# A change to a kernel

A Trainium2 kernel in Tile for eight cores. Each change is traced through the code before it is run; then its result is given, and at the end why.

## The inputs

From the reference program:

~~~python
kernel_name = 'mk_sandwich_d1_jaxref_r8_29403e'
_drawn_inputs = setup_float32
def setup_float32(seed: int=0):
    np.random.seed(seed)
    _w = jnp.asarray
    def _L0_attn_setup():
        import jax, jax.numpy as jnp
        import numpy as np
        import math
        B, L, D, H = (32, 64, 512, 32)
        HD = D // H
        key = jax.random.key(0)
        ks = jax.random.split(key, 9)
        s = 1.0 / math.sqrt(D)
        return {'x': jax.random.normal(ks[0], (B, L, D), jnp.float32), 'Wq': jax.random.normal(ks[1], (D, D), jnp.float32) * s, 'bq': jax.random.normal(ks[2], (D,), jnp.float32) * s, 'Wk': jax.random.normal(ks[3], (D, D), jnp.float32) * s, 'bk': jax.random.normal(ks[4], (D,), jnp.float32) * s, 'Wv': jax.random.normal(ks[5], (D, D), jnp.float32) * s, 'bv': jax.random.normal(ks[6], (D,), jnp.float32) * s, 'Wo': jax.random.normal(ks[7], (D, D), jnp.float32) * s, 'bo': jax.random.normal(ks[8], (D,), jnp.float32) * s}
    _L0_attn_in = _L0_attn_setup()
    def _L0_ffn_setup():
        import jax, jax.numpy as jnp
        import numpy as np
        THRESH_FACTOR = 0.7
        def _bitlinear(x, w, scale):
            w_abs = jnp.abs(w)
            thr = jnp.mean(w_abs) * THRESH_FACTOR
            wq = jnp.sign(w) * (w_abs > thr).astype(w.dtype)
            w_scaled = wq * scale
            return jnp.einsum('bsd,od->bso', x, w_scaled)
        key = jax.random.key(0)
        k1, k2, k3, k4 = jax.random.split(key, 4)
        dim, hidden = (512, 2048)
        x = jax.random.normal(k1, (2, 256, dim), dtype=jnp.float32)
        gate_w = jax.random.normal(k2, (hidden, dim), dtype=jnp.float32) / np.sqrt(dim)
        up_w = jax.random.normal(k3, (hidden, dim), dtype=jnp.float32) / np.sqrt(dim)
        down_w = jax.random.normal(k4, (dim, hidden), dtype=jnp.float32) / np.sqrt(hidden)
        return {'x': x, 'gate_w': gate_w, 'gate_scale': jnp.ones((hidden, 1), jnp.float32), 'up_w': up_w, 'up_scale': jnp.ones((hidden, 1), jnp.float32), 'down_w': down_w, 'down_scale': jnp.ones((dim, 1), jnp.float32)}
    _L0_ffn_in = _L0_ffn_setup()
    _d = {'L0_attn_x': _L0_attn_in['x'], 'L0_attn_Wq': _L0_attn_in['Wq'], 'L0_attn_bq': _L0_attn_in['bq'], 'L0_attn_Wk': _L0_attn_in['Wk'], 'L0_attn_bk': _L0_attn_in['bk'], 'L0_attn_Wv': _L0_attn_in['Wv'], 'L0_attn_bv': _L0_attn_in['bv'], 'L0_attn_Wo': _L0_attn_in['Wo'], 'L0_attn_bo': _L0_attn_in['bo'], 'L0_ffn_gate_w': _L0_ffn_in['gate_w'], 'L0_ffn_gate_scale': _L0_ffn_in['gate_scale'], 'L0_ffn_up_w': _L0_ffn_in['up_w'], 'L0_ffn_up_scale': _L0_ffn_in['up_scale'], 'L0_ffn_down_w': _L0_ffn_in['down_w'], 'L0_ffn_down_scale': _L0_ffn_in['down_scale']}
    _x0 = _d['L0_attn_x']
    _d['L0_attn_x'] = jax.random.normal(jax.random.fold_in(jax.random.key(0), 1), (2, 512, 512), dtype=_x0.dtype)
    del _x0
    return _d
def setup_float32(seed=0):
    import zlib
    import numpy as np
    out = dict(_drawn_inputs(seed))
    spreads = {'L0_ffn_gate_scale': (1.0, 0.2),
     'L0_ffn_up_scale': (1.0, 0.2),
     'L0_ffn_down_scale': (1.0, 0.2)}
    factors = {}
    for name, (base, spread) in spreads.items():
        noise = np.random.default_rng([zlib.crc32(name.encode()), seed]).standard_normal(out[name].shape)
        drawn = base * np.exp(spread * noise) if base else spread * noise
        out[name] = jnp.asarray(drawn.astype(out[name].dtype))
    for name, factor in factors.items():
        out[name] = (out[name] * factor).astype(out[name].dtype)
    return out
def setup_inputs():
    return {k: jnp.asarray(v).astype(jnp.bfloat16) for k, v in setup_float32(0).items()}
~~~

## The kernel

This version passes the check below. Parts that the changes do not touch are left out, as marked.

~~~python
import concourse.bass as bass
from concourse import mybir
BF = mybir.dt.bfloat16
F32 = mybir.dt.float32
I32 = mybir.dt.int32
ET = mybir.EngineType
ALU = mybir.AluOpType
ACTF = mybir.ActivationFunctionType
AX = mybir.AxisListType
RG = [list(range(8))]
ALL = ("core_a", "core_b", "hbm")
HG = ("core_b", "hbm")
BIG = -1.0e30
SAFE = 75.0
def input_shard_spec():
    return {
        "L0_attn_x": (None, ALL, None),
        "L0_attn_Wq": (HG, None), "L0_attn_bq": (HG,),
        "L0_attn_Wk": (HG, None), "L0_attn_bk": (HG,),
        "L0_attn_Wv": (HG, None), "L0_attn_bv": (HG,),
        "L0_attn_Wo": (ALL, None),
        "L0_ffn_gate_w": (ALL, None),
        "L0_ffn_up_w": (ALL, None), "L0_ffn_up_scale": (ALL, None),
        "L0_ffn_down_w": (None, ALL),
    }
def kernel(tc, ins, outs):
    nc = tc.nc
    out = outs[0]
    V, A, T, G, S = nc.vector, nc.scalar, nc.tensor, nc.gpsimd, nc.sync
# ... lines 30 to 36 left out
    ):
        man = tc.manual_schedule(engines={ET.Pool, ET.SP, ET.PE, ET.Activation, ET.DVE})
        man.__enter__()
        x = sb.tile([128, 512], BF, name="x")
        S.dma_start(out=x[:], in_=ins["L0_attn_x"].rearrange("b t d -> (b t) d"))
        A.preload_act_table_set("natural_log_exp_and_others")
        wqkv = sb.tile([128, 3, 512], BF, name="wqkv")
        for i, n in enumerate(("Wk", "Wq", "Wv")):
            S.dma_start(out=wqkv[:, i, :], in_=ins["L0_attn_" + n][:, :])
        gw = sb.tile([128, 2, 512], BF, name="gw")
        S.dma_start(out=gw[:], in_=ins["L0_ffn_gate_w"].rearrange("(t p) d -> p t d", p=128))
        uw = sb.tile([128, 2, 512], BF, name="uw")
        S.dma_start(out=uw[:], in_=ins["L0_ffn_up_w"].rearrange("(t p) d -> p t d", p=128))
        dw = sb.tile([128, 4, 256], BF, name="dw")
        S.dma_start(out=dw[:], in_=ins["L0_ffn_down_w"].rearrange("(t p) d -> p t d", p=128))
        vecs = cp.tile([128, 1], BF, name="vecs")
        with nc.allow_non_contiguous_dma("small vector"):
            S.dma_start(out=vecs[:, 0:1], in_=ins["L0_attn_bq"].rearrange("(p o) -> p o", o=1))
        bvr = cp.tile([1, 128], BF, name="bvr")
        S.dma_start(out=bvr[:], in_=ins["L0_attn_bv"].rearrange("(o d) -> o d", o=1))
        wo = sb.tile([64, 512], BF, name="wo")
        S.dma_start(out=wo[:], in_=ins["L0_attn_Wo"][:, :])
        gsr = cp.tile([16, 128], BF, name="gsr")
        S.dma_start(out=gsr[:], in_=ins["L0_ffn_gate_scale"].rearrange("(r p) o -> r (p o)", p=128))
        usb = cp.tile([128, 2], BF, name="usb")
        with nc.allow_non_contiguous_dma("small vector"):
            S.dma_start(out=usb[:], in_=ins["L0_ffn_up_scale"].rearrange("(t p) o -> p (t o)", p=128))
        scd = cp.tile([128, 512], BF, name="scd")
        S.dma_start(out=scd[:], in_=ins["L0_ffn_down_scale"].rearrange("h o -> (o h)").partition_broadcast(128))
        bor = cp.tile([1, 512], BF, name="bor")
        S.dma_start(out=bor[:], in_=ins["L0_attn_bo"].rearrange("(o d) -> o d", o=1))
        xh = []
        for h in range(2):
            t = sb.tile([64, 512], BF, name="xh%d" % h)
            for b in range(2):
                S.dma_start(out=t[32 * b:32 * b + 32, :], in_=ins["L0_attn_x"][b, 32 * h:32 * h + 32, :])
            xh.append(t)
        idn = cp.tile([128, 128], BF, name="idn")
        G.memset(idn[:], 1.0)
        G.affine_select(out=idn[:], in_=idn[:], compare_op=ALU.is_equal, fill=0.0, base=0,
                        pattern=[[-1, 128]], channel_multiplier=1)
        maskq = cp.tile([128, 128], BF, name="maskq")
        G.memset(maskq[:], 0.0)
        G.affine_select(out=maskq[:], in_=maskq[:], compare_op=ALU.is_ge, fill=BIG, base=0,
                        pattern=[[-1, 128]], channel_multiplier=1)
        maskk = cp.tile([128, 128], BF, name="maskk")
        G.memset(maskk[:], 0.0)
        G.affine_select(out=maskk[:], in_=maskk[:], compare_op=ALU.is_ge, fill=BIG, base=0,
                        pattern=[[1, 128]], channel_multiplier=-1)
        epst = cp.tile([128, 1], F32, name="epst")
        V.memset(epst[:], 1e-5)
        nhalf = cp.tile([128, 1], F32, name="nhalf")
        V.memset(nhalf[:], -0.5)
        onesf = cp.tile([128, 128], F32, name="onesf")
        V.memset(onesf[:], 1.0 / (2048 * 512))
        ones = cp.tile([128, 128], BF, name="ones")
        V.memset(ones[:], 1.0)
        sl = sb.tile([128, 2, 2, 256], BF, name="sl")
        V.memset(sl[:], 0.0)
        dpat = cp.tile([128, 2, 32], BF, name="dpat")
# ... lines 97 to 99 left out
        vz = sb.tile([128, 4, 4, 2, 32], BF, name="vz")
        V.memset(vz[:], 0.0)
        xg = sb.tile([128, 4, 8, 64], BF, name="xg")
        ms_all = sb.tile([128, 8, 3], F32, name="ms_all")
        og = [sb.tile([128, 8, 32], BF, name="og%d" % h) for h in range(2)]
        wgu = [[sb.tile([128, 8, 4, 128], BF, name="wgu%d%d" % (t, g)) for g in range(2)] for t in range(2)]
        wdn = [sb.tile([128, 8, 512], BF, name="wdn%d" % t) for t in range(2)]
        wot = sb.tile([128, 8, 4, 64], BF, name="wot")
        fin = [sb.tile([128, 8, 256], BF, name="fin%d" % h) for h in range(2)]
# ... lines 109 to 112 left out
        sem = list(cc.sems)
        def gather(dst, src):
            n = dst
            nd = len(src.shape) - 1
            ax = " ".join("abc"[:nd])
            s = sem.pop()
            if nd > 1:
                dst = dst.rearrange("p r %s -> p r (%s)" % (ax, ax))
                src = src.rearrange("p %s -> p (%s)" % (ax, ax))
            cc.remote_dma_broadcast_einops(dst, src, remote_sem=s, repeat="R p f -> S p R f")
            cc.wait_inc(s, 16, acquire=[n])
        dm = cp.tile([128, 2, 8, 64], BF, name="dm")
# ... lines 125 to 129 left out
        def stats(src, nm):
            st = wk.tile([src.shape[0], 6], F32, name=nm + "st")
            V.bn_stats(out=st[:], in_=src)
            mv = wk.tile([src.shape[0], 2], F32, name=nm + "mv")
            V.bn_aggr(out=mv[:], in_=st[:])
            return mv
        mv = stats(x[:], "l1")
        pm = cp.tile([128, 2], F32, name="pm")
        V.reduce_sum(out=pm[:], in_=idn[:].rearrange("p (j a d) -> p a j d", j=4, a=2), axis=AX.XY)
        pmq = cp.tile([128, 2], F32, name="pmq")
        V.tensor_scalar(out=pmq[:], in0=pm[:], scalar1=0.25, scalar2=None, op0=ALU.mult)
        hself = cp.tile([128, 8], F32, name="hself")
        V.reduce_sum(out=hself[:], in_=idn[:].rearrange("p (h d) -> p h d", h=8), axis=AX.X)
        hsel = cp.tile([128, 8], BF, name="hsel")
        V.tensor_copy(out=hsel[:], in_=hself[:])
        lnv = wk.tile([128, 1], F32, name="lnv")
        A.activation(out=lnv[:], in_=mv[:, 1:2], func=ACTF.Ln, bias=epst[:])
        rs1 = wk.tile([128, 1], F32, name="rs1")
        A.activation(out=rs1[:], in_=lnv[:], func=ACTF.Exp, scale=-0.5)
        xn = sb.tile([128, 512], BF, name="xn")
        V.tensor_scalar(out=xn[:], in0=x[:], scalar1=mv[:, 0:1], scalar2=rs1[:], op0=ALU.subtract, op1=ALU.mult)
        wT = sb.tile([128, 3, 4, 128], BF, name="wT")
        def w_transpose(i, cpy):
            tq = ps_m.tile([128, 4, 128], BF, name="tq", tag="m")
            for k in range(4):
                T.transpose(tq[:, k, :], wqkv[:, i, 128 * k:128 * k + 128], idn[:])
            cpy(out=wT[:, i, :, :], in_=tq[:])
        def warm(n, w=512):
            wm = ps_m.tile([128, 512], F32, name="wm", tag="m")
            for _ in range(n):
                T.matmul(wm[:, 0:w], lhsT=idn[:], rhs=wT[:, 0].rearrange("p k c -> p (k c)")[:, 0:w],
                         start=True, stop=True)
        w_transpose(0, A.copy)
        xnt = sb.tile([128, 8, 4, 64], BF, name="xnt")
        tps = [ps_s.tile([128, 3 if i == 0 else 1, 128], BF, name="tp%d" % i, tag="s") for i in range(2)]
# ... lines 165 to 173 left out
        msum = sb.tile([128, 3], F32, name="msum")
        for i, w in enumerate((gw, uw)):
            junk = wk.tile([128, 1024], BF, name="junk")
            A.activation(out=junk[:], in_=w[:].rearrange("p a b -> p (a b)"), func=ACTF.Abs,
                         accum_out=msum[:, i:i + 1])
        V.tensor_reduce(out=msum[:, 2:3], in_=dw[:].rearrange("p a b -> p (a b)"), axis=AX.X, op=ALU.add,
                        apply_absolute_value=True)
# ... lines 181 to 183 left out
        raw = [sb.tile([128, 2, 4, 128], BF, name="raw%d" % t) for t in range(3)]
        def raw_gu(t, cpy):
            tr = ps_s.tile([128, 2, 4, 128], BF, name="tr", tag="s")
            for g, w in enumerate((gw, uw)):
                for k in range(4):
                    T.transpose(tr[:, g, k, :], w[:, t, 128 * k:128 * k + 128], idn[:])
            cpy(out=raw[t][:], in_=tr[:])
        raw_gu(0, V.tensor_copy)
        raw_gu(1, V.tensor_copy)
        wot_s = sb.tile([128, 4, 64], BF, name="wot_s")
        tw = ps_m.tile([128, 4, 64], BF, name="tw", tag="m")
        for k in range(4):
            T.transpose(tw[:, k, :], wo[:, 128 * k:128 * k + 128], idn[0:64, 0:64])
        A.copy(out=wot_s[:], in_=tw[:])
        gather(wot[:], wot_s[:])
        bqf = cp.tile([128, 1], F32, name="bqf")
        V.tensor_copy(out=bqf[:], in_=vecs[:])
        usf = cp.tile([128, 2], F32, name="usf")
        V.tensor_copy(out=usf[:], in_=usb[:])
        pms = ps_s.tile([128, 24], F32, name="pms", tag="s")
        T.matmul(pms[:], lhsT=onesf[:], rhs=ms_all[:].rearrange("p r c -> p (r c)"), start=True, stop=True)
        tg = ps_m.tile([128, 16], BF, name="tg", tag="m")
        T.transpose(tg[:], gsr[:], idn[0:16, 0:16])
        gsc = cp.tile([128, 16], F32, name="gsc")
        A.copy(out=gsc[:], in_=tg[:])
        mean = sb.tile([128, 3], F32, name="mean")
        V.reduce_sum(out=mean[:], in_=pms[:].rearrange("p (r c) -> p c r", r=8), axis=AX.X)
        thr = sb.tile([128, 2, 3], F32, name="thr")
# ... lines 212 to 214 left out
        def ternary_ops(t, i):
            dst = sb.tile([128, 512], BF, name="tern%d%d" % (t, i))
            src = (raw[t][:, i] if i < 2 else raw[2][:, t]).rearrange("p k c -> p (k c)")
            gt = sb.tile([128, 512], BF, name="gt%d%d" % (t, i))
            lt = sb.tile([128, 512], BF, name="lt%d%d" % (t, i))
            hi, lo = thr[:, 0, i:i + 1], thr[:, 1, i:i + 1]
            if i < 2:
                return dst, [
                    lambda: V.tensor_scalar(out=gt[:], in0=src, scalar1=hi, scalar2=None, op0=ALU.is_gt),
                    lambda: V.tensor_scalar(out=lt[:], in0=src, scalar1=lo, scalar2=None, op0=ALU.is_lt),
                    lambda: V.tensor_tensor(out=dst[:], in0=gt[:], in1=lt[:], op=ALU.subtract)]
            us = usf[:, t:t + 1]
            return dst, [
                lambda: V.tensor_scalar(out=gt[:], in0=src, scalar1=hi, scalar2=us, op0=ALU.is_gt, op1=ALU.mult),
                lambda: V.tensor_scalar(out=lt[:], in0=src, scalar1=lo, scalar2=us, op0=ALU.is_lt, op1=ALU.mult),
                lambda: V.tensor_tensor(out=gt[:], in0=gt[:], in1=lt[:], op=ALU.subtract),
                lambda: V.tensor_tensor(out=dst[:], in0=gt[:], in1=scd[:], op=ALU.mult)]
        w_c00, ops = ternary_ops(0, 0)
        for f in ops:
            f()
        qz = sb.tile([128, 2, 512], BF, name="qz")
        qT = sb.tile([128, 512], BF, name="qT")
        kT = sb.tile([128, 512], BF, name="kT")
        sq = sb.tile([128, 2, 512], BF, name="sq")
        pk = [ps_o.tile([128, 256], F32, name="pk%d" % i, tag="po%d" % i) for i in range(2)]
        pq = [ps_m.tile([128, 256], F32, name="pq%d" % i, tag="m") for i in range(2)]
# ... lines 241 to 244 left out
        A.copy(out=kT[:, 0:256], in_=pk[0][:])
        V.tensor_copy(out=kT[:, 256:512], in_=pk[1][:])
        V.tensor_tensor(out=sq[:, 1, :], in0=kT[:], in1=kT[:], op=ALU.mult)
# ... lines 248 to 251 left out
        A.activation(out=qT[:, 0:256], in_=pq[0][:], func=ACTF.Identity, bias=bqf[:])
        V.tensor_scalar(out=qT[:, 256:512], in0=pq[1][:], scalar1=bqf[:], scalar2=None, op0=ALU.add)
        A.activation(out=sq[:, 0, 0:256], in_=pq[0][:], func=ACTF.Square, bias=bqf[:])
        V.tensor_tensor(out=sq[:, 0, 256:512], in0=qT[:, 256:512], in1=qT[:, 256:512], op=ALU.mult)
        for a in range(2):
            V.tensor_scalar(out=qz[:, a, :], in0=qT[:], scalar1=pmq[:, a:a + 1], scalar2=None, op0=ALU.mult)
        pv = ps_s.tile([128, 4, 128], F32, name="pv", tag="s")
        def v_proj(ts):
            for t in ts:
                for k in range(4):
                    T.matmul(pv[:, t, :], lhsT=xg[:, k, 2 * t:2 * t + 2, :].rearrange("p r t -> p (r t)"),
                             rhs=wT[:, 2, k, :], start=(k == 0), stop=False)
                T.matmul(pv[:, t, :], lhsT=ones[0:1, :], rhs=bvr[:], start=False, stop=True)
        pn = ps_o.tile([128, 2, 4, 8], F32, name="pn", tag="po0")
        for t in range(4):
            T.matmul(pn[:, 1, t, :], lhsT=sq[:, 1, 128 * t:128 * t + 128], rhs=hsel[:], start=True, stop=True)
        v_proj((0,))
        for t in range(4):
            T.matmul(pn[:, 0, t, :], lhsT=sq[:, 0, 128 * t:128 * t + 128], rhs=hsel[:], start=True, stop=True)
        nmx = sb.tile([128, 2], BF, name="nmx")
        V.tensor_reduce(out=nmx[:], in_=pn[:].rearrange("p i t h -> p i (t h)"), axis=AX.X, op=ALU.max)
        pb = ps_o.tile([1, 2, 128], BF, name="pb", tag="po1")
        for i in range(2):
            T.transpose(pb[:, i, :], nmx[:, i:i + 1], idn[:])
        v_proj((1, 2, 3))
        for a in range(2):
            A.copy(out=vz[:, :, :, a, 16 * a:16 * a + 16],
                   in_=pv[:].rearrange("p t (j a d) -> p t j a d", j=4, a=2)[:, :, :, a, :])
        bmx = sb.tile([1, 2], F32, name="bmx")
        V.tensor_reduce(out=bmx[:], in_=pb[:], axis=AX.X, op=ALU.max)
        flag = sb.tile([1, 1], I32, name="flag")
        V.tensor_scalar(out=flag[:], in0=bmx[:, 0:1], scalar1=bmx[:, 1:2], scalar2=0.98 * 16.0 * SAFE * SAFE,
                        op0=ALU.mult, op1=ALU.is_gt)
        def segs(u):
            if u < 2:
                return [(u, 0, 0), (u, 1, 256)]
            return [(a, kb, 256 * a + 128 * (kb - 2)) for a in range(2) for kb in (2, 3)]
        po = [None, None]
        units = [(h, jp, u) for h in range(2) for jp in range(2) for u in range(3)]
        sps, pts = {}, {}
        def s_unit(i):
            h, jp, u = units[i]
            ps = ps_s.tile([128, 2, 512], F32, name="ps", tag="s")
            for (a, kb, o) in segs(u):
                n = 256 - 64 * kb
                for jj in range(2):
                    g = slice(32 * (2 * jp + jj), 32 * (2 * jp + jj) + 32)
                    T.matmul(ps[:, jj, o:o + n], lhsT=kT[g, 128 * kb:128 * kb + 128],
                             rhs=qz[g, a, 256 * h + 64 * kb:256 * h + 256], start=True, stop=True,
                             tile_position=(g.start, 0))
            sps[i] = ps
        s_unit(0)
        s_unit(1)
        trd = ps_m.tile([128, 2, 4, 128], BF, name="trd", tag="m")
        for t in range(2):
            for d in range(4):
                T.transpose(trd[:, t, d, :], dw[:, d, 128 * t:128 * t + 128], idn[:])
        warm(3)
        mvx, xc, vxe = [], [], []
        for h in range(2):
            st = wk.tile([64, 6], F32, name="xst")
            V.bn_stats(out=st[:], in_=xh[h][:])
            mv = sb.tile([64, 2], F32, name="mvx%d" % h)
            V.bn_aggr(out=mv[:], in_=st[:])
            c = sb.tile([64, 512], F32, name="xc%d" % h)
            V.tensor_scalar(out=c[:], in0=xh[h][:], scalar1=mv[:, 0:1], scalar2=None, op0=ALU.subtract)
            v = sb.tile([64, 1], F32, name="vxe%d" % h)
            V.tensor_scalar(out=v[:], in0=mv[:, 1:2], scalar1=1e-5, scalar2=None, op0=ALU.add)
            mvx.append(mv)
            xc.append(c)
            vxe.append(v)
        pair = cp.tile([128, 128], F32, name="pair")
        for i in range(2):
            V.tensor_tensor(out=pair[:, 64 * i:64 * i + 64], in0=idn[:, 0:64], in1=idn[:, 64:128], op=ALU.add)
        V.tensor_scalar(out=pair[:], in0=pair[:], scalar1=0.5, scalar2=None, op0=ALU.mult)
        epsr = cp.tile([1, 2], F32, name="epsr")
        V.memset(epsr[:, 0:1], 0.0)
        V.memset(epsr[:, 1:2], 1e-5)
        oner = cp.tile([1, 128], F32, name="oner")
        V.memset(oner[:], 1.0)
        fv = nc.values_load(flag[0:1, 0:1], engines=[ET.PE, ET.Activation, ET.DVE], min_val=0, max_val=1,
                            skip_runtime_bounds_check_because="flag is 0 or 1 by construction")
        slow_sem = tc.alloc_semaphore("slow")
        with tc.If(fv > 0):
            slow_attention(nc, tc, slow_sem, sb, ps_o, ps_m, (sps[0], sps[1]), idn, qz, kT, vz, dpat, sl, maskq, maskk)
        def e_unit(i):
            h, jp, u = units[i]
            ps = sps.pop(i)
            pt = wk.tile([128, 2, 512], BF, name="pt", bufs=4)
            if u < 2:
                A.activation(out=pt[:, :, 0:448], in_=ps[:, :, 0:448], func=ACTF.Exp)
                blk = pt[:].rearrange("p j (g c) -> p (j g) c", c=256)[:, :, 0:64]
            else:
                A.activation(out=pt[:].rearrange("p j (g c) -> p j g c", c=256)[:, :, :, 0:192],
                             in_=ps[:].rearrange("p j (g c) -> p j g c", c=256)[:, :, :, 0:192], func=ACTF.Exp)
                blk = pt[:].rearrange("p j (g c) -> p (j g) c", c=128)[:, :, 0:64]
            V.tensor_tensor(out=blk, in0=blk, in1=dm[:, h, 0:blk.shape[1], :], op=ALU.mult)
            pts[i] = pt
        def pv_unit(i):
            h, jp, u = units[i]
            pt = pts.pop(i)
            if jp == 0 and u == 0:
                po[h] = ps_o.tile([128, 2, 256], F32, name="po%d" % h)
                T.matmul(po[h][:].rearrange("p a q -> p (a q)"), lhsT=idn[:],
                         rhs=sl[:, h].rearrange("p a q -> p (a q)"), start=True, stop=False, skip_group_check=True)
            for (a, kb, o) in segs(u):
                n = 256 - 64 * kb
                for jj in range(2):
                    last = (u == 2 and a == 1 and kb == 3)
                    c0 = 64 * jp + 32 * jj
                    c1 = 64 * (1 - jp) + 32 * jj
                    T.matmul(po[h][c0:c0 + 32, 0, 64 * kb:256], lhsT=vz[:, kb, 2 * jp + jj, a, :],
                             rhs=pt[:, jj, o:o + n], start=False, stop=last, tile_position=(0, c0),
                             skip_group_check=True)
                    T.matmul(po[h][c1:c1 + 32, 1, 64 * kb:256], lhsT=dpat[:, a, :],
                             rhs=pt[:, jj, o:o + n], start=False, stop=last, tile_position=(0, c1),
                             skip_group_check=True)
        def normalise(h):
            lnd = wk.tile([128, 256], F32, name="lnd")
            A.activation(out=lnd[:], in_=po[h][:, 1, :], func=ACTF.Ln)
            rec = wk.tile([128, 256], F32, name="rec")
            A.activation(out=rec[:], in_=lnd[:], func=ACTF.Exp, scale=-1.0)
            ot = sb.tile([128, 256], BF, name="ot%d" % h)
            for i in range(2):
                r0, r1 = 64 * i, 64 * (1 - i)
                V.tensor_tensor(out=ot[r0:r0 + 64, :], in0=po[h][r0:r0 + 64, 0, :], in1=rec[r1:r1 + 64, :],
                                op=ALU.mult)
            s = sem.pop()
            cc.remote_dma_broadcast_einops(og[h][:], ot[:].rearrange("p (s t) -> p s t", s=8), remote_sem=s,
                                           rearrange="R p S f -> S p R f")
            cc.wait_inc(s, 16, acquire=[og[h][:]])
        def rstd(mv, nm):
            ve = wk.tile([64, 1], F32, name=nm + "ve")
            V.tensor_scalar(out=ve[:], in0=mv[:, 1:2], scalar1=1e-5, scalar2=None, op0=ALU.add)
            rs = wk.tile([64, 1], F32, name=nm + "rs")
            G.tensor_tensor(out=rs[:], in0=ve[:], in1=nhalf[0:64, :], op=ALU.pow)
            return rs
        def proj_mm(h, pp=None, ks=(0, 1, 2, 3)):
            if pp is None:
                pp = ps_m.tile([64, 512], F32, name="pp", tag="m")
                for b in range(2):
                    T.matmul(pp[32 * b:32 * b + 32, :], lhsT=ones[0:1, 0:32], rhs=bor[:], start=True, stop=False,
                             tile_position=(0, 32 * b), skip_group_check=True)
            for k in ks:
                for b in range(2):
                    T.matmul(pp[32 * b:32 * b + 32, :], lhsT=og[h][:, 4 * b + k, :], rhs=wot[:, :, k, :],
                             start=False, stop=(k == 3), tile_position=(0, 32 * b), skip_group_check=True)
            return pp
        def ln2(h, pp):
            mv = stats(pp[:], "l2")
            rs2 = rstd(mv, "l2")
            junk = wk.tile([64, 512], BF, name="cvj")
            cv = wk.tile([64, 1], F32, name="cv")
            V.scalar_tensor_tensor(out=junk[:], in0=pp[:], scalar=2.0 / 512, in1=xc[h][:], op0=ALU.mult, op1=ALU.mult,
                                   accum_out=cv[:])
            return mv, rs2, cv
        def ln3(h, pp, mv, rs2, cv):
            va = wk.tile([64, 1], F32, name="va")
            V.scalar_tensor_tensor(out=va[:], in0=mv[:, 1:2], scalar=rs2[:], in1=cv[:], op0=ALU.mult, op1=ALU.add)
            V.scalar_tensor_tensor(out=va[:], in0=va[:], scalar=rs2[:], in1=vxe[h][:], op0=ALU.mult, op1=ALU.add)
            rs3 = wk.tile([64, 1], F32, name="rs3")
            G.tensor_tensor(out=rs3[:], in0=va[:], in1=nhalf[0:64, :], op=ALU.pow)
            n = wk.tile([64, 512], F32, name="n")
            V.tensor_scalar(out=n[:], in0=pp[:], scalar1=mv[:, 0:1], scalar2=rs2[:], op0=ALU.subtract, op1=ALU.mult)
            x1c = sb.tile([64, 512], F32, name="x1c%d" % h)
            V.tensor_tensor(out=x1c[:], in0=n[:], in1=xc[h][:], op=ALU.add)
            xn2 = sb.tile([64, 512], BF, name="xn2%d" % h)
            V.tensor_scalar(out=xn2[:], in0=x1c[:], scalar1=rs3[:], scalar2=None, op0=ALU.mult)
            return x1c, xn2
        def ln3_t(h, xn2):
            xT = sb.tile([128, 4, 64], BF, name="xT%d" % h)
            t2 = ps_m.tile([128, 4, 64], BF, name="t2", tag="m")
            for k in range(4):
                T.transpose(t2[:, k, :], xn2[:, 128 * k:128 * k + 128], idn[0:64, 0:64])
            V.tensor_copy(out=xT[:], in_=t2[:])
            return xT
        def x1_wide(h, x1c):
            x1w = sb.tile([128, 256], F32, name="x1w%d" % h)
            for i in range(2):
                A.activation(out=x1w[64 * i:64 * i + 64, :], in_=x1c[:, 256 * i:256 * i + 256], func=ACTF.Identity,
                             bias=mvx[h][:, 0:1])
            return x1w
        hid = [sb.tile([128, 16, 64], BF, name="hid%d" % h) for h in range(2)]
        SUB = ((0, 4), (4, 4), (8, 4), (12, 2), (14, 2))
        def up_mm(h, xT, u):
            m0, n = SUB[u]
            pg = ps_s.tile([128, 2, 512], F32, name="pg", tag="s")
            for g in range(2):
                for i in range(n):
                    t, r = (m0 + i) // 8, (m0 + i) % 8
                    for k in range(4):
                        T.matmul(pg[:, g, 64 * i:64 * i + 64], lhsT=wgu[t][g][:, r, k, :],
                                 rhs=xT[:, k, :], start=(k == 0), stop=(k == 3))
            return pg
        def up_act(h, pg, u):
            m0, n = SUB[u]
            sg = wk.tile([128, 256], F32, name="sg")
            for i in range(n):
                m = 2 * ((m0 + i) % 8) + (m0 + i) // 8
                A.activation(out=sg[:, 64 * i:64 * i + 64], in_=pg[:, 0, 64 * i:64 * i + 64], func=ACTF.Silu,
                             scale=gsc[:, m:m + 1])
            V.tensor_tensor(out=hid[h][:, m0:m0 + n, :].rearrange("p a b -> p (a b)"),
                            in0=pg[:, 1, 0:64 * n], in1=sg[:, 0:64 * n], op=ALU.mult)
        def down_mm(h):
            pd = ps_m.tile([128, 256], F32, name="pd", tag="m")
            for m in range(16):
                for d in range(2):
                    T.matmul(pd[64 * d:64 * d + 64, :], lhsT=hid[h][:, m, :],
                             rhs=wdn[m // 8][:, m % 8, 256 * d:256 * d + 256],
                             start=(m == 0), stop=(m == 15), tile_position=(0, 64 * d), skip_group_check=True)
            return pd
        def finish(h, pd, x1w):
            mv = stats(pd[:], "l4")
            pst = ps_o.tile([128, 2], F32, name="pst%d" % h, tag="po%d" % h)
            T.matmul(pst[:], lhsT=oner[:], rhs=epsr[:], start=True, stop=False)
            T.matmul(pst[:], lhsT=pair[:], rhs=mv[:], start=False, stop=True)
            mn = wk.tile([128, 2], F32, name="mn4")
            V.tensor_copy(out=mn[:], in_=pst[:])
            dl = wk.tile([128, 1], F32, name="dl")
            V.tensor_tensor(out=dl[:], in0=mv[:, 0:1], in1=mn[:, 0:1], op=ALU.subtract)
            V.scalar_tensor_tensor(out=dl[:], in0=dl[:], scalar=dl[:], in1=mn[:, 1:2], op0=ALU.mult, op1=ALU.add)
            rs = wk.tile([128, 1], F32, name="rs4")
            G.tensor_tensor(out=rs[:], in0=dl[:], in1=nhalf[:], op=ALU.pow)
            y = wk.tile([128, 256], F32, name="y")
            V.tensor_scalar(out=y[:], in0=pd[:], scalar1=mn[:, 0:1], scalar2=rs[:], op0=ALU.subtract, op1=ALU.mult)
            yo = sb.tile([128, 256], BF, name="yo%d" % h)
            V.tensor_tensor(out=yo[:], in0=y[:], in1=x1w[:], op=ALU.add)
            gather(fin[h][:], yo[:])
        gather(wgu[0][0][:].rearrange("p r k c -> p r (k c)"), w_c00[:])
        todo = []
        dst = {}
        for (t, i) in ((0, 1), (1, 0), (1, 1), (0, 2), (1, 2)):
            w, ops = ternary_ops(t, i)
# ... lines 485 to 487 left out
        for f in todo[0:3]:
            f()
        todo = todo[3:]
        gather(*dst[(0, 1)])
        for i in range(12):
            e_unit(i)
            if i == 0:
                warm(3)
# ... lines 496 to 504 left out
            if i in (1, 2):
                gather(*dst[(1, i - 1)])
            if i == 7:
                normalise(0)
                gather(*dst[(0, 2)])
                gather(*dst[(1, 2)])
            if i < 9:
                warm(1, 256)
            if i == 10:
                pp0 = proj_mm(0, None, (0, 1))
        pv_unit(11)
        proj_mm(0, pp0, (2, 3))
        mr0 = ln2(0, pp0)
        normalise(1)
        A.preload_act_table(ACTF.Silu)
        warm(6)
        x1c0, xn20 = ln3(0, pp0, *mr0)
        pp1 = proj_mm(1)
        xT0 = ln3_t(0, xn20)
        pg = up_mm(0, xT0, 0)
        mr1 = ln2(1, pp1)
        pgn = up_mm(0, xT0, 1)
        up_act(0, pg, 0)
        x1c1, xn21 = ln3(1, pp1, *mr1)
        for u in range(1, 5):
            pg, pgn = pgn, (up_mm(0, xT0, u + 1) if u < 4 else None)
            up_act(0, pg, u)
        x1w0 = x1_wide(0, x1c0)
        xT1 = ln3_t(1, xn21)
        pd0 = down_mm(0)
        x1w1 = x1_wide(1, x1c1)
        pg = up_mm(1, xT1, 0)
        for u in range(5):
# ... lines 538 to 540 left out
            if u == 0:
                finish(0, pd0, x1w0)
        finish(1, down_mm(1), x1w1)
# ... lines 544 to 551 left out
def slow_attention(nc, tc, sem, sb, ps_o, ps_m, ss, idn, qz, kT, vz, dpat, sl, maskq, maskk):
    V, A, T = nc.vector, nc.scalar, nc.tensor
    qn = sb.tile([128, 2, 512], BF, name="qn")
    kn = sb.tile([128, 2, 512], BF, name="kn")
    vd = sb.tile([128, 4, 4, 2, 64], BF, name="vd")
    e = sb.tile([128, 2], F32, name="e")
    ne = sb.tile([128, 2], F32, name="ne")
    mpad = sb.tile([128, 128], BF, name="mpad")
    spt = sb.tile([128, 2, 2, 512], BF, name="spt")
    rec = sb.tile([128, 512], F32, name="srec")
    tm = ps_m.tile([128, 128], BF, name="tm", tag="m")
    pb = [ps_o.tile([128, 512], F32, name="pslow%d" % jp, tag="po%d" % jp) for jp in range(2)]
    count = [0]
    def step(eng, *fs):
        if count[0]:
            eng.wait_ge(sem, count[0])
        for f in fs:
            last = f()
        last.then_inc(sem, 1)
        count[0] += 1
# ... lines 572 to 643 left out
~~~

## The check

Each version is built for the chip and then run in the instruction-level simulator with its race detector on. The run must end, and the outputs must be finite and agree with the reference within bounds. A version can fail by a data race, a semaphore race, a deadlock, NaN or inf, wrong values, a read of memory that it has not written, or a refusal by the build. The simulator fills memory that was never written with NaN and refuses most reads of bytes that still belong to an earlier tile. Tile gives a tile its slot at its first write; tiles of one tag take their slots in the order in which the code first writes them, while other ready work may be reordered; a deadlock over slots is found when the kernel is built.

## Change 1, to the kernel above

~~~diff
--- before.py
+++ after.py
@@ -67,9 +67,11 @@
         S.dma_start(out=bor[:], in_=ins["L0_attn_bo"].rearrange("(o d) -> o d", o=1))
         xh = []
         for h in range(2):
-            t = sb.tile([64, 512], BF, name="xh%d" % h)
+            t = sb.tile([128, 256], BF, name="xh%d" % h)
             for b in range(2):
-                S.dma_start(out=t[32 * b:32 * b + 32, :], in_=ins["L0_attn_x"][b, 32 * h:32 * h + 32, :])
+                for d in range(2):
+                    S.dma_start(out=t[64 * d + 32 * b:64 * d + 32 * b + 32, :],
+                                in_=ins["L0_attn_x"][b, 32 * h:32 * h + 32, 256 * d:256 * d + 256])
             xh.append(t)
         idn = cp.tile([128, 128], BF, name="idn")
         G.memset(idn[:], 1.0)
@@ -127,10 +129,24 @@
             G.affine_select(out=dm[:, h].rearrange("p g (r t) -> p g r t", r=2),
                             in_=dm[:, h].rearrange("p g (r t) -> p g r t", r=2), compare_op=ALU.is_ge, fill=0.0,
                             base=32 * h, pattern=[[0, 8], [64, 2], [1, 32]], channel_multiplier=-1)
+        pair = cp.tile([128, 128], F32, name="pair")
+        hdif = cp.tile([128, 128], F32, name="hdif")
+        for i in range(2):
+            g = slice(64 * i, 64 * i + 64)
+            G.tensor_tensor(out=pair[:, g], in0=idn[:, 0:64], in1=idn[:, 64:128], op=ALU.add)
+            G.tensor_tensor(out=hdif[:, g], in0=idn[:, 64 * i:64 * i + 64], in1=idn[:, 64 - 64 * i:128 - 64 * i],
+                            op=ALU.subtract)
+        for t in (pair, hdif):
+            G.tensor_scalar(out=t[:], in0=t[:], scalar1=0.5, scalar2=None, op0=ALU.mult)
+        epsr = cp.tile([1, 3], F32, name="epsr")
+        G.memset(epsr[:], 0.0)
+        G.memset(epsr[:, 1:2], 1e-5)
+        oner = cp.tile([1, 128], F32, name="oner")
+        G.memset(oner[:], 1.0)
         def stats(src, nm):
             st = wk.tile([src.shape[0], 6], F32, name=nm + "st")
             V.bn_stats(out=st[:], in_=src)
-            mv = wk.tile([src.shape[0], 2], F32, name=nm + "mv")
+            mv = sb.tile([src.shape[0], 2], F32, name=nm + "mv")
             V.bn_aggr(out=mv[:], in_=st[:])
             return mv
         mv = stats(x[:], "l1")
@@ -196,6 +212,18 @@
             T.transpose(tw[:, k, :], wo[:, 128 * k:128 * k + 128], idn[0:64, 0:64])
         A.copy(out=wot_s[:], in_=tw[:])
         gather(wot[:], wot_s[:])
+        mvx, xc = [], []
+        for h in range(2):
+            m = sb.tile([128, 2], F32, name="mvx%d" % h)
+            for b in range(2):
+                for d in range(2):
+                    r = 64 * d + 32 * b
+                    G.tensor_copy(out=m[r:r + 32, :], in_=mv[64 * b + 32 * h:64 * b + 32 * h + 32, :])
+            c = sb.tile([128, 256], F32, name="xc%d" % h)
+            G.tensor_scalar(out=c[:], in0=xh[h][:], scalar1=m[:, 0:1], scalar2=None, op0=ALU.subtract)
+            G.tensor_scalar(out=m[:, 1:2], in0=m[:, 1:2], scalar1=1e-5, scalar2=None, op0=ALU.add)
+            mvx.append(m)
+            xc.append(c)
         bqf = cp.tile([128, 1], F32, name="bqf")
         V.tensor_copy(out=bqf[:], in_=vecs[:])
         usf = cp.tile([128, 2], F32, name="usf")
@@ -262,21 +290,23 @@
                     T.matmul(pv[:, t, :], lhsT=xg[:, k, 2 * t:2 * t + 2, :].rearrange("p r t -> p (r t)"),
                              rhs=wT[:, 2, k, :], start=(k == 0), stop=False)
                 T.matmul(pv[:, t, :], lhsT=ones[0:1, :], rhs=bvr[:], start=False, stop=True)
+        v_proj(range(4))
         pn = ps_o.tile([128, 2, 4, 8], F32, name="pn", tag="po0")
         for t in range(4):
             T.matmul(pn[:, 1, t, :], lhsT=sq[:, 1, 128 * t:128 * t + 128], rhs=hsel[:], start=True, stop=True)
-        v_proj((0,))
         for t in range(4):
             T.matmul(pn[:, 0, t, :], lhsT=sq[:, 0, 128 * t:128 * t + 128], rhs=hsel[:], start=True, stop=True)
+        warm(3)
         nmx = sb.tile([128, 2], BF, name="nmx")
         V.tensor_reduce(out=nmx[:], in_=pn[:].rearrange("p i t h -> p i (t h)"), axis=AX.X, op=ALU.max)
         pb = ps_o.tile([1, 2, 128], BF, name="pb", tag="po1")
         for i in range(2):
             T.transpose(pb[:, i, :], nmx[:, i:i + 1], idn[:])
-        v_proj((1, 2, 3))
         for a in range(2):
             A.copy(out=vz[:, :, :, a, 16 * a:16 * a + 16],
                    in_=pv[:].rearrange("p t (j a d) -> p t j a d", j=4, a=2)[:, :, :, a, :])
+        w_c01, ops01 = ternary_ops(0, 1)
+        ops01[0]()
         bmx = sb.tile([1, 2], F32, name="bmx")
         V.tensor_reduce(out=bmx[:], in_=pb[:], axis=AX.X, op=ALU.max)
         flag = sb.tile([1, 1], I32, name="flag")
@@ -307,28 +337,6 @@
             for d in range(4):
                 T.transpose(trd[:, t, d, :], dw[:, d, 128 * t:128 * t + 128], idn[:])
         warm(3)
-        mvx, xc, vxe = [], [], []
-        for h in range(2):
-            st = wk.tile([64, 6], F32, name="xst")
-            V.bn_stats(out=st[:], in_=xh[h][:])
-            mv = sb.tile([64, 2], F32, name="mvx%d" % h)
-            V.bn_aggr(out=mv[:], in_=st[:])
-            c = sb.tile([64, 512], F32, name="xc%d" % h)
-            V.tensor_scalar(out=c[:], in0=xh[h][:], scalar1=mv[:, 0:1], scalar2=None, op0=ALU.subtract)
-            v = sb.tile([64, 1], F32, name="vxe%d" % h)
-            V.tensor_scalar(out=v[:], in0=mv[:, 1:2], scalar1=1e-5, scalar2=None, op0=ALU.add)
-            mvx.append(mv)
-            xc.append(c)
-            vxe.append(v)
-        pair = cp.tile([128, 128], F32, name="pair")
-        for i in range(2):
-            V.tensor_tensor(out=pair[:, 64 * i:64 * i + 64], in0=idn[:, 0:64], in1=idn[:, 64:128], op=ALU.add)
-        V.tensor_scalar(out=pair[:], in0=pair[:], scalar1=0.5, scalar2=None, op0=ALU.mult)
-        epsr = cp.tile([1, 2], F32, name="epsr")
-        V.memset(epsr[:, 0:1], 0.0)
-        V.memset(epsr[:, 1:2], 1e-5)
-        oner = cp.tile([1, 128], F32, name="oner")
-        V.memset(oner[:], 1.0)
         fv = nc.values_load(flag[0:1, 0:1], engines=[ET.PE, ET.Activation, ET.DVE], min_val=0, max_val=1,
                             skip_runtime_bounds_check_because="flag is 0 or 1 by construction")
         slow_sem = tc.alloc_semaphore("slow")
@@ -345,7 +353,7 @@
                 A.activation(out=pt[:].rearrange("p j (g c) -> p j g c", c=256)[:, :, :, 0:192],
                              in_=ps[:].rearrange("p j (g c) -> p j g c", c=256)[:, :, :, 0:192], func=ACTF.Exp)
                 blk = pt[:].rearrange("p j (g c) -> p (j g) c", c=128)[:, :, 0:64]
-            V.tensor_tensor(out=blk, in0=blk, in1=dm[:, h, 0:blk.shape[1], :], op=ALU.mult)
+            G.tensor_tensor(out=blk, in0=blk, in1=dm[:, h, 0:blk.shape[1], :], op=ALU.mult)
             pts[i] = pt
         def pv_unit(i):
             h, jp, u = units[i]
@@ -380,56 +388,71 @@
             cc.remote_dma_broadcast_einops(og[h][:], ot[:].rearrange("p (s t) -> p s t", s=8), remote_sem=s,
                                            rearrange="R p S f -> S p R f")
             cc.wait_inc(s, 16, acquire=[og[h][:]])
-        def rstd(mv, nm):
-            ve = wk.tile([64, 1], F32, name=nm + "ve")
-            V.tensor_scalar(out=ve[:], in0=mv[:, 1:2], scalar1=1e-5, scalar2=None, op0=ALU.add)
-            rs = wk.tile([64, 1], F32, name=nm + "rs")
-            G.tensor_tensor(out=rs[:], in0=ve[:], in1=nhalf[0:64, :], op=ALU.pow)
-            return rs
-        def proj_mm(h, pp=None, ks=(0, 1, 2, 3)):
-            if pp is None:
-                pp = ps_m.tile([64, 512], F32, name="pp", tag="m")
-                for b in range(2):
-                    T.matmul(pp[32 * b:32 * b + 32, :], lhsT=ones[0:1, 0:32], rhs=bor[:], start=True, stop=False,
-                             tile_position=(0, 32 * b), skip_group_check=True)
-            for k in ks:
-                for b in range(2):
-                    T.matmul(pp[32 * b:32 * b + 32, :], lhsT=og[h][:, 4 * b + k, :], rhs=wot[:, :, k, :],
-                             start=False, stop=(k == 3), tile_position=(0, 32 * b), skip_group_check=True)
+        def proj_mm(h):
+            pp = ps_o.tile([128, 512], F32, name="pp%d" % h, tag="po%d" % h)
+            for k in (-1, 0, 1, 2, 3):
+                for d in range(2):
+                    for b in range(2):
+                        r = 64 * d + 32 * b
+                        if k < 0:
+                            lhsT, rhs = ones[0:1, 0:32], bor[:, 256 * d:256 * d + 256]
+                        else:
+                            lhsT, rhs = og[h][:, 4 * b + k, :], wot[:, 4 * d:4 * d + 4, k, :]
+                        T.matmul(pp[r:r + 32, 0:256], lhsT=lhsT, rhs=rhs, start=(k < 0), stop=(k == 3),
+                                 tile_position=(0, r), skip_group_check=True)
             return pp
-        def ln2(h, pp):
-            mv = stats(pp[:], "l2")
-            rs2 = rstd(mv, "l2")
-            junk = wk.tile([64, 512], BF, name="cvj")
-            cv = wk.tile([64, 1], F32, name="cv")
-            V.scalar_tensor_tensor(out=junk[:], in0=pp[:], scalar=2.0 / 512, in1=xc[h][:], op0=ALU.mult, op1=ALU.mult,
-                                   accum_out=cv[:])
-            return mv, rs2, cv
-        def ln3(h, pp, mv, rs2, cv):
-            va = wk.tile([64, 1], F32, name="va")
-            V.scalar_tensor_tensor(out=va[:], in0=mv[:, 1:2], scalar=rs2[:], in1=cv[:], op0=ALU.mult, op1=ALU.add)
-            V.scalar_tensor_tensor(out=va[:], in0=va[:], scalar=rs2[:], in1=vxe[h][:], op0=ALU.mult, op1=ALU.add)
-            rs3 = wk.tile([64, 1], F32, name="rs3")
-            G.tensor_tensor(out=rs3[:], in0=va[:], in1=nhalf[0:64, :], op=ALU.pow)
-            n = wk.tile([64, 512], F32, name="n")
-            V.tensor_scalar(out=n[:], in0=pp[:], scalar1=mv[:, 0:1], scalar2=rs2[:], op0=ALU.subtract, op1=ALU.mult)
-            x1c = sb.tile([64, 512], F32, name="x1c%d" % h)
-            V.tensor_tensor(out=x1c[:], in0=n[:], in1=xc[h][:], op=ALU.add)
-            xn2 = sb.tile([64, 512], BF, name="xn2%d" % h)
-            V.tensor_scalar(out=xn2[:], in0=x1c[:], scalar1=rs3[:], scalar2=None, op0=ALU.mult)
-            return x1c, xn2
+        def moments(pp, nm, cov=None):
+            st = wk.tile([128, 6], F32, name=nm + "st")
+            V.bn_stats(out=st[:], in_=pp[:, 0:256])
+            mv = sb.tile([128, 3], F32, name=nm + "mv")
+            n = 2
+            if cov is not None:
+                n = 3
+                junk = wk.tile([128, 256], BF, name="cvj")
+                V.scalar_tensor_tensor(out=junk[:], in0=pp[:, 0:256], scalar=4.0 / 512, in1=cov, op0=ALU.mult,
+                                       op1=ALU.mult, accum_out=mv[:, 2:3])
+            V.bn_aggr(out=mv[:, 0:2], in_=st[:])
+            return mv, n
+        def combine(pp, mv, n, nm):
+            pst = pp[:, 256:257 + n]
+            T.matmul(pst[:, 0:n], lhsT=oner[:], rhs=epsr[:, 0:n], start=True, stop=False, skip_group_check=True)
+            T.matmul(pst[:, 0:n], lhsT=pair[:], rhs=mv[:, 0:n], start=False, stop=True, skip_group_check=True)
+            T.matmul(pst[:, n:n + 1], lhsT=hdif[:], rhs=mv[:, 0:1], start=True, stop=True, skip_group_check=True)
+            mm = sb.tile([128, 4], F32, name=nm + "mm")
+            V.tensor_copy(out=mm[:, 0:n + 1], in_=pst)
+            ve = sb.tile([128, 1], F32, name=nm + "ve")
+            G.tensor_scalar(out=ve[:], in0=mm[:, n:n + 1], scalar1=mm[:, n:n + 1], scalar2=mm[:, 1:2], op0=ALU.mult,
+                            op1=ALU.add)
+            rs = sb.tile([128, 1], F32, name=nm + "rs")
+            G.tensor_tensor(out=rs[:], in0=ve[:], in1=nhalf[:], op=ALU.pow)
+            return mm, ve, rs
+        def ln23(h, pp, mm, ve, rs2):
+            t = sb.tile([128, 5], F32, name="l3t%d" % h)
+            G.tensor_scalar(out=t[:, 0:1], in0=ve[:], scalar1=1e-5, scalar2=rs2[:], op0=ALU.subtract, op1=ALU.mult)
+            G.tensor_scalar(out=t[:, 1:2], in0=t[:, 0:1], scalar1=mm[:, 2:3], scalar2=rs2[:], op0=ALU.add,
+                            op1=ALU.mult)
+            G.tensor_tensor(out=t[:, 2:3], in0=t[:, 1:2], in1=mvx[h][:, 1:2], op=ALU.add)
+            rs3 = sb.tile([128, 1], F32, name="rs3%d" % h)
+            G.tensor_tensor(out=rs3[:], in0=t[:, 2:3], in1=nhalf[:], op=ALU.pow)
+            V.tensor_tensor(out=t[:, 3:4], in0=mm[:, 0:1], in1=rs2[:], op=ALU.mult)
+            x1c = sb.tile([128, 256], F32, name="x1c%d" % h)
+            V.scalar_tensor_tensor(out=x1c[:], in0=pp[:, 0:256], scalar=rs2[:], in1=xc[h][:], op0=ALU.mult,
+                                   op1=ALU.add)
+            G.tensor_tensor(out=t[:, 4:5], in0=mvx[h][:, 0:1], in1=t[:, 3:4], op=ALU.subtract)
+            xn2 = sb.tile([128, 256], BF, name="xn2%d" % h)
+            V.tensor_scalar(out=xn2[:], in0=x1c[:], scalar1=t[:, 3:4], scalar2=rs3[:], op0=ALU.subtract, op1=ALU.mult)
+            return x1c, xn2, t[:, 4:5]
         def ln3_t(h, xn2):
             xT = sb.tile([128, 4, 64], BF, name="xT%d" % h)
-            t2 = ps_m.tile([128, 4, 64], BF, name="t2", tag="m")
-            for k in range(4):
-                T.transpose(t2[:, k, :], xn2[:, 128 * k:128 * k + 128], idn[0:64, 0:64])
-            V.tensor_copy(out=xT[:], in_=t2[:])
+            t2 = ps_m.tile([128, 2, 128], BF, name="t2", tag="m")
+            for k in range(2):
+                T.transpose(t2[:, k, :], xn2[:, 128 * k:128 * k + 128], idn[:])
+            V.tensor_copy(out=xT[:].rearrange("p (d k) t -> p d k t", d=2),
+                          in_=t2[:].rearrange("p k (d t) -> p d k t", d=2))
             return xT
-        def x1_wide(h, x1c):
+        def x1_wide(h, x1c, bias):
             x1w = sb.tile([128, 256], F32, name="x1w%d" % h)
-            for i in range(2):
-                A.activation(out=x1w[64 * i:64 * i + 64, :], in_=x1c[:, 256 * i:256 * i + 256], func=ACTF.Identity,
-                             bias=mvx[h][:, 0:1])
+            A.activation(out=x1w[:], in_=x1c[:], func=ACTF.Identity, bias=bias)
             return x1w
         hid = [sb.tile([128, 16, 64], BF, name="hid%d" % h) for h in range(2)]
         SUB = ((0, 4), (4, 4), (8, 4), (12, 2), (14, 2))
@@ -453,46 +476,36 @@
             V.tensor_tensor(out=hid[h][:, m0:m0 + n, :].rearrange("p a b -> p (a b)"),
                             in0=pg[:, 1, 0:64 * n], in1=sg[:, 0:64 * n], op=ALU.mult)
         def down_mm(h):
-            pd = ps_m.tile([128, 256], F32, name="pd", tag="m")
+            pd = ps_m.tile([128, 512], F32, name="pd", tag="m")
             for m in range(16):
                 for d in range(2):
-                    T.matmul(pd[64 * d:64 * d + 64, :], lhsT=hid[h][:, m, :],
+                    T.matmul(pd[64 * d:64 * d + 64, 0:256], lhsT=hid[h][:, m, :],
                              rhs=wdn[m // 8][:, m % 8, 256 * d:256 * d + 256],
                              start=(m == 0), stop=(m == 15), tile_position=(0, 64 * d), skip_group_check=True)
             return pd
-        def finish(h, pd, x1w):
-            mv = stats(pd[:], "l4")
-            pst = ps_o.tile([128, 2], F32, name="pst%d" % h, tag="po%d" % h)
-            T.matmul(pst[:], lhsT=oner[:], rhs=epsr[:], start=True, stop=False)
-            T.matmul(pst[:], lhsT=pair[:], rhs=mv[:], start=False, stop=True)
-            mn = wk.tile([128, 2], F32, name="mn4")
-            V.tensor_copy(out=mn[:], in_=pst[:])
-            dl = wk.tile([128, 1], F32, name="dl")
-            V.tensor_tensor(out=dl[:], in0=mv[:, 0:1], in1=mn[:, 0:1], op=ALU.subtract)
-            V.scalar_tensor_tensor(out=dl[:], in0=dl[:], scalar=dl[:], in1=mn[:, 1:2], op0=ALU.mult, op1=ALU.add)
-            rs = wk.tile([128, 1], F32, name="rs4")
-            G.tensor_tensor(out=rs[:], in0=dl[:], in1=nhalf[:], op=ALU.pow)
+        def finish(h, pd, x1w, mv, n):
+            mm, ve, rs = combine(pd, mv, n, "l4%d" % h)
             y = wk.tile([128, 256], F32, name="y")
-            V.tensor_scalar(out=y[:], in0=pd[:], scalar1=mn[:, 0:1], scalar2=rs[:], op0=ALU.subtract, op1=ALU.mult)
+            V.tensor_scalar(out=y[:], in0=pd[:, 0:256], scalar1=mm[:, 0:1], scalar2=None, op0=ALU.subtract)
             yo = sb.tile([128, 256], BF, name="yo%d" % h)
-            V.tensor_tensor(out=yo[:], in0=y[:], in1=x1w[:], op=ALU.add)
+            V.scalar_tensor_tensor(out=yo[:], in0=y[:], scalar=rs[:], in1=x1w[:], op0=ALU.mult, op1=ALU.add)
             gather(fin[h][:], yo[:])
         gather(wgu[0][0][:].rearrange("p r k c -> p r (k c)"), w_c00[:])
         todo = []
         dst = {}
         for (t, i) in ((0, 1), (1, 0), (1, 1), (0, 2), (1, 2)):
-            w, ops = ternary_ops(t, i)
+            w, ops = ternary_ops(t, i) if (t, i) != (0, 1) else (w_c01, ops01[1:])
             out_ = (wgu[t][i][:].rearrange("p r k c -> p r (k c)") if i < 2 else wdn[t][:])
             dst[(t, i)] = (out_, w[:])
             todo += ops
-        for f in todo[0:3]:
+        for f in todo[0:2]:
             f()
-        todo = todo[3:]
+        todo = todo[2:]
         gather(*dst[(0, 1)])
         for i in range(12):
             e_unit(i)
             if i == 0:
-                warm(3)
+                warm(2)
             if i + 2 < 12:
                 s_unit(i + 2)
             if i >= 1:
@@ -502,45 +515,52 @@
             for f in todo[0:2]:
                 f()
             todo = todo[2:]
-            if i in (1, 2):
-                gather(*dst[(1, i - 1)])
+            if i == 1:
+                gather(*dst[(1, 0)])
             if i == 7:
                 normalise(0)
+                gather(*dst[(1, 1)])
                 gather(*dst[(0, 2)])
-                gather(*dst[(1, 2)])
             if i < 9:
                 warm(1, 256)
             if i == 10:
-                pp0 = proj_mm(0, None, (0, 1))
+                pp0 = proj_mm(0)
+                m0 = moments(pp0, "l20", xc[0][:])
+        c0 = combine(pp0, *m0, "l20")
         pv_unit(11)
-        proj_mm(0, pp0, (2, 3))
-        mr0 = ln2(0, pp0)
+        x1c0, xn20, b0 = ln23(0, pp0, *c0)
         normalise(1)
+        gather(*dst[(1, 2)])
         A.preload_act_table(ACTF.Silu)
-        warm(6)
-        x1c0, xn20 = ln3(0, pp0, *mr0)
-        pp1 = proj_mm(1)
+        warm(3)
         xT0 = ln3_t(0, xn20)
         pg = up_mm(0, xT0, 0)
-        mr1 = ln2(1, pp1)
         pgn = up_mm(0, xT0, 1)
         up_act(0, pg, 0)
-        x1c1, xn21 = ln3(1, pp1, *mr1)
-        for u in range(1, 5):
+        pp1 = proj_mm(1)
+        m1 = moments(pp1, "l21", xc[1][:])
+        pg, pgn = pgn, up_mm(0, xT0, 2)
+        c1 = combine(pp1, *m1, "l21")
+        up_act(0, pg, 1)
+        x1c1, xn21, b1 = ln23(1, pp1, *c1)
+        for u in range(2, 5):
             pg, pgn = pgn, (up_mm(0, xT0, u + 1) if u < 4 else None)
             up_act(0, pg, u)
-        x1w0 = x1_wide(0, x1c0)
-        xT1 = ln3_t(1, xn21)
+            if u == 3:
+                xT1 = ln3_t(1, xn21)
+        pg = up_mm(1, xT1, 0)
         pd0 = down_mm(0)
-        x1w1 = x1_wide(1, x1c1)
-        pg = up_mm(1, xT1, 0)
+        x1w0 = x1_wide(0, x1c0, b0)
+        x1w1 = x1_wide(1, x1c1, b1)
+        md0 = moments(pd0, "l40")
         for u in range(5):
             pgn = up_mm(1, xT1, u + 1) if u < 4 else None
             up_act(1, pg, u)
             pg = pgn
-            if u == 0:
-                finish(0, pd0, x1w0)
-        finish(1, down_mm(1), x1w1)
+            if u == 1:
+                finish(0, pd0, x1w0, *md0)
+        pd1 = down_mm(1)
+        finish(1, pd1, x1w1, *moments(pd1, "l41"))
         cc_ctx.__exit__(None, None, None)
         for h in range(2):
             for d in range(2):
~~~

### Trace

1. The hunks in order:
 - `xh`: shape [64,512] becomes [128,256], and four DMAs per h.
 - Constants: `pair`, `epsr`, `oner` are moved early onto Pool, and `hdif` is new. `stats` takes its `mv` from `sb`.
 - `mvx`, `xc` are built on Pool from LN1's `mv`.
 - `v_proj(range(4))` goes before `pn`; `warm(3)` (tag m) is added; the first op of (0,1) is issued early.
 - The old x-statistics block is removed.
 - The mask multiply moves from DVE to Pool.
 - `proj_mm`, `moments`, `combine`, `ln23`, `ln3_t`, `x1_wide` are new or rewritten. `pp` moves to tags po0/po1.
 - `pd` becomes a full bank, with statistics in columns 256 and up.
 - Gathers and the tail are reordered.

2. `xh` layout. Row `64*d + 32*b + t` holds x[b, 32h+t, 256d:256d+256]. The four starts are 0, 32, 64, 96, so all 128 rows are written. `x` is "(b t) d" with 64 tokens per core, so token (b, 32h+t) is row 64b+32h+t. The copy `in_=mv[64 * b + 32 * h:...]` to `m[r:r + 32]` takes exactly that row. For h=1, b=1, d=0: rows 96..127 go to 32..63. The name `mv` is `stats(x[:], "l1")`; the old later rebinding sat after this point and is removed. The new `sb` tile has its own name, "l1mv". Lines 165 to 173 and 181 to 183 are left out; nothing printed rebinds `mv`.

3. Do the Pool copies race with the Pool reads that follow? They cross partitions, and the Trainium skill's page on the GPSIMD engine says that program order is no barrier between Q7 cores. `xc` reads `m[:, 0:1]` of all rows, possibly written by another core only if the output partitions change owner. Output partition p is always served by the core of one instruction's output, and in any case the tracked read-after-write on tile `m` gets a wait. The operands are in SBUF, 32 partitions, starts at quadrant edges.

4. Constants. `pair[:, g]` is idn[:,0:64]+idn[:,64:128], times 0.5: the mean of rows j and 64+j. `hdif` for i=0 is idn[:,0:64]-idn[:,64:128]; for i=1 the slices are 64:128 and `64 - 64 * i:128 - 64 * i` = 0:64, the opposite sign. Both halves get ±(m0-m1)/2. `epsr` is [0, 1e-5, 0]; the whole tile is cleared first, so its third column is defined.

5. Moved `v_proj`. It reads `xg`, `wT[:, 2]`, `ones`, `bvr`. Are they written by then? The first call stood a few lines below with the same operands, and K/Q projections precede both. `pv` is 4×128 fp32, one bank; each group finishes before the next starts, so a later `start` clears only bits of finished columns. `pn` waits for the two readers of `pk[0]`'s slot, and those are earlier in text. `warm(3)` needs a tag-m slot held by `pq`; its readers (two ACT, one DVE) all precede. No slot cycle.

6. Early ternary op. `ternary_ops(0, 1)` is called once; `ops01[0]()` writes `gt01`. Later `ops01[1:]` gives 2 ops, then 3+3+4+4=14. `todo[0:2]` runs the two before `gather(*dst[(0, 1)])`. In the loop, two ops per trip: trips 0-1 run 4, so (1,0) with 3 is finished at its gather at i=1. Trip 2 brings 6, which finishes (1,1); trip 4 brings 10, (0,2); trip 6 brings 14, (1,2). Gathers at i=7 and after `normalise(1)` come later. (0,2) still first reads `raw[2]` at trip 3, as before, so the omitted copy of `trd` keeps its relative place.

7. Gathers. Before: (0,1), (1,0), (1,1), og0, (0,2), (1,2), og1, two fins. After: the same set, reordered. Does `sem` run out? The number of pops is equal. Every core runs the same text, so the pops pair up. `wdn[1]` is waited for before `down_mm(0)`, `wgu[1][1]` before `up_mm`.

8. Mask multiply on Pool. `blk` and `dm` are SBUF bf16, legal for Pool. For u<2 the exp writes columns 0:448, and `blk` touches 0:64 and 256:320. For u=2 the exp writes 0:192 of each 256, and `blk` touches 0:64 and 128:192. All bytes are written. `pt` has 4 buffers, and `pv_unit(i-1)` runs in trip i, so e_unit(4) needs pv_unit(0), issued in trip 1. Could Pool block on a gather wait that needs this multiply? Every wait in its queue depends only on earlier text on symmetric cores: at i=7 `normalise(0)` needs multiplies 0..5, already queued. Pool has no part in the `If` and gets no `fv`; its mask multiply waits for ACT's exp after it.

9. `proj_mm`. `pp` [128,512] fp32 is 2 KiB, one bank, tag po0. `po[0]`'s last readers are in `normalise(0)` at i=7; `pp0` is first written at i=10. `pp1` follows `normalise(1)`. Quadrant starts: k=-1 issues r=0, 32, 64, 96 each with `start=True`, each clearing only its own bank × quadrant by the Trainium skill's PSUM page. k=0..3 then add. `wot[:, 4 * d:4 * d + 4, k, :]` is 256 columns from 256d, matching `bor[:, 256 * d:...]`.

10. `combine` in the same bank. Does its `start=True` destroy `pp[:, 0:256]`? The flag clears bits, not data, and the projection is complete, so only data survives and no later add targets it. The pair matmul adds onto columns 0:n with bits just set. The hdif matmul clears again and writes column n. For n=3 the slice 256:260 is fully written before `tensor_copy`. Is PE writing while DVE reads `pp`? The pair matmul needs `mv`, but the oner matmul does not; it touches the same bank as `moments`' reads. Tile's per-tensor bank tracker orders two engines in one bank, since both are accesses of `pp`. The later reads in `ln23` are ordered likewise. `pd` is the same with n=2, columns 256:259.

11. Arithmetic. Variance: mean of half variances + d² + 1e-5 is `ve`. Covariance: 4/512 times 0.5 is 2/512; `xc` is centred over all 512. `ln23`: t0=var·rs2; t1=var·rs2²+2cov·rs2; t2 adds var_x+1e-5 from `m[:, 1:2]`. `x1c` is pp·rs2+xc, and subtracting t3=mean·rs2 centres it; t4=mean_x−t3 restores x1. No term is lost. The finish gives (pd−mean)·rs+x1w. Columns of `t` are each written before being read, by Pool or DVE under tracking. `mv` column 2 is not read when n=2.

12. Operands. Pool reads `mm`, `ve`, `rs2`, `t`, all SBUF; none is in PSUM. DVE instructions take at most one PSUM tensor each, and all new DVE operands start at partition 0. Pool's `tensor_scalar` with an immediate and a pointer is an unproved form; the Trainium skill states scalars as constant or [P,1].

13. `ln3_t`. Transposing chunk k of [128,256] gives feature 256d+128k+p at column 64d+token; `"p (d k) t -> p d k t"` puts it at index 2d+k, equal to the feature block. Each token row order 32b+t matches `hid` and `fin`.

14. Tail slots. Tag s, taken as two slots: units 0, 1, act 0, unit 2, act 1, unit 3, act 2, unit 4, act 3, act 4, then (1,0), (1,1). Each third write follows the act that frees its slot. Tag m: t2(0), t2(1), pd0, pd1; `finish(0)` at u=1 reads `pd0` before `down_mm(1)`. `up_mm(1, xT1, 0)` follows `ln3_t(1)` at u=3, whose `xn21` was made before the loop.

15. Space. `hdif` adds 512 bytes; `xh`, `xc`, `x1c`, `xn2` halve per partition. No growth.

16. No step leads to a failure. The riskiest new access is the statistics group opened in the bank that still holds `pp[:, 0:256]`; it closes because `start=True` clears only bits and `T.matmul(pst[:, 0:n], lhsT=pair[:], rhs=mv[:, 0:n], start=False` touches only columns 256 and up. Residual doubt lies in Pool operand forms and the heavier Pool queue. The forecast is a pass.

Verdict before the run: it passes the check (chance of passing: 80 in 100).

### Result

The version passed the check.

## Why change 1 passed

A near version read memory that it had not written, or went out of bounds:

~~~text
concourse.bass_interp.WorkerFailure: Worker process crashed during simulation: 2 (exit code 1), 3 (exit code 1), 4 (exit code 1), 5 (exit code 1), 6 (exit code 1), 8 (exit code 1)
Worker 2 raised RuntimeError: Attempt to read data for psum tensor pd_1523 (id: 59) accessed memory that's potentially conflicting with
- trd_432 (line 335, id: 21)
(The other workers' errors are in this exception's `raised`, and on stderr.)
~~~

From that version to this one:

~~~diff
--- before.py
+++ after.py
@@ -415,12 +415,12 @@
             return mv, n
         def combine(pp, mv, n, nm):
-            pst = pp[:, 256:260]
+            pst = pp[:, 256:257 + n]
             T.matmul(pst[:, 0:n], lhsT=oner[:], rhs=epsr[:, 0:n], start=True, stop=False, skip_group_check=True)
             T.matmul(pst[:, 0:n], lhsT=pair[:], rhs=mv[:, 0:n], start=False, stop=True, skip_group_check=True)
-            T.matmul(pst[:, 3:4], lhsT=hdif[:], rhs=mv[:, 0:1], start=True, stop=True, skip_group_check=True)
+            T.matmul(pst[:, n:n + 1], lhsT=hdif[:], rhs=mv[:, 0:1], start=True, stop=True, skip_group_check=True)
             mm = sb.tile([128, 4], F32, name=nm + "mm")
-            V.tensor_copy(out=mm[:], in_=pst)
+            V.tensor_copy(out=mm[:, 0:n + 1], in_=pst)
             ve = sb.tile([128, 1], F32, name=nm + "ve")
-            G.tensor_scalar(out=ve[:], in0=mm[:, 3:4], scalar1=mm[:, 3:4], scalar2=mm[:, 1:2], op0=ALU.mult,
+            G.tensor_scalar(out=ve[:], in0=mm[:, n:n + 1], scalar1=mm[:, n:n + 1], scalar2=mm[:, 1:2], op0=ALU.mult,
                             op1=ALU.add)
             rs = sb.tile([128, 1], F32, name=nm + "rs")
~~~

The place most likely to break was the small statistics block kept in the same bank as the matmul result. `combine` serves two widths: n = 3 for `pp` and n = 2 for `pd`. In the passing version `pst = pp[:, 256:257 + n]`. For n = 2 the matmuls write columns 256 and 257 (`pst[:, 0:n]`) and column 258 (`pst[:, n:n + 1]`), and `V.tensor_copy(out=mm[:, 0:n + 1], in_=pst)` reads exactly 256 to 258. For n = 3 the four columns 256 to 259 are written and read.

The near version fixed the block at `pp[:, 256:260]` and put the `hdif` result at `pst[:, 3:4]`. With n = 2 column 258 was written by nothing, yet the copy read it. The message reports this for `pd`: a read of it met bytes of `trd`, an earlier tag-m tile that fills 2 KiB. The message names the tiles and not the column, but column 258 follows from the code: `down_mm` writes columns 0 to 255 of `pd`, the near `combine` wrote 256, 257 and 259, and its copy read 256 to 259. `pp` was safe there because n = 3 fills all four.

The rule, that most reads of bytes still belonging to an earlier tile are refused, comes from the check and the message.

The trace in hindsight. The forecast was right. Step 10 decided it, with "the same with n=2, columns 256:259"; step 16 named the accumulate bits as the riskiest access instead of this coverage.

Step 3 is false in "Output partition p is always served by the core of one instruction's output": cores count from the operand's start, so the copy into `m[32:64]` runs on cores 0 and 1, and the full-height read of those rows on 2 and 3. The tracked wait it names is what protects them.

Step 5 is unsupported in "the two readers of `pk[0]`'s slot": only one reader is printed, `A.copy(out=kT[:, 0:256], in_=pk[0][:])`.

Step 8 is wrong to place gather waits in Pool's queue. `cc.wait_inc` as called here executes nothing and holds no engine; this core's later reads and writes of the acquired buffer wait for the count. Pool can be held by the data that its own instructions and sends need.

Step 14's two slots rest on left-out pool lines. The pass settles for the build and simulator step 12's doubt about Pool's mixed scalar operands; a chip was not run.

To carry over. When one helper serves calls of different widths inside a shared PSUM tile, list for each width the columns written and the columns copied out, and check that they are the same set.
